# A change to a kernel

A Trainium2 kernel in Tile for eight cores. Each change is traced through the code before it is run; then its result is given, and at the end why.

## The inputs

From the reference program:

~~~python
kernel_name = 'mk_xattn_ffn_d2_seqx_r2_599342'
~~~

The reference program's inputs, by name, type and shape, before any split over the cores:

~~~text
x: bfloat16 [8, 100, 512]
ctx_1024: bfloat16 [8, 722, 512]
L0_xattn_w_q: bfloat16 [512, 512]
L0_xattn_w_k: bfloat16 [512, 512]
L0_xattn_w_v: bfloat16 [512, 512]
L0_xattn_w_o: bfloat16 [512, 512]
L0_ffn_gate_w: bfloat16 [8, 512]
L0_ffn_balance_bias: bfloat16 [8]
L0_ffn_w1: bfloat16 [8, 1024, 512]
L0_ffn_w2: bfloat16 [8, 512, 1024]
L1_xattn_Wq: bfloat16 [512, 512]
L1_xattn_bq: bfloat16 [512]
L1_xattn_Wk: bfloat16 [512, 512]
L1_xattn_bk: bfloat16 [512]
L1_xattn_Wv: bfloat16 [512, 512]
L1_xattn_bv: bfloat16 [512]
L1_xattn_Wo: bfloat16 [512, 512]
L1_xattn_bo: bfloat16 [512]
L1_ffn_Wg: bfloat16 [8, 512]
L1_ffn_ln_scale: bfloat16 [8, 512]
L1_ffn_ln_bias: bfloat16 [8, 512]
L1_ffn_W1: bfloat16 [8, 512, 128]
L1_ffn_b1: bfloat16 [8, 128]
L1_ffn_W2: bfloat16 [8, 128, 512]
L1_ffn_b2: bfloat16 [8, 512]
~~~

## The kernel

This version passes the check below.

~~~python
from concourse import mybir, bass
from concourse.masks import make_identity
BF = mybir.dt.bfloat16
F32 = mybir.dt.float32
U32 = mybir.dt.uint32
AF = mybir.ActivationFunctionType
OP = mybir.AluOpType
AX = mybir.AxisListType
ET = mybir.EngineType
CORES = ("core_a", "core_b", "hbm")
T = 100
D = 512
NK = 722
NKP = 768
KL = NK - 640
HK = 361
NH = 16
E = 8
GROUPS = [list(range(8))]
SCALE = 1.0 / (32.0 ** 0.5)
SHIFT = 32.0
SUM_LO, SUM_HI = 1e-28, 1e34
def input_shard_spec():
    return {
        "x": (CORES, None, None),
        "ctx_1024": (CORES, None, None),
        "L0_ffn_w1": (CORES, None, None),
        "L0_ffn_w2": (CORES, None, None),
    }
def kernel(tc, ins, outs):
    nc = tc.nc
    with tc.sbuf_pool(name="sb", bufs=1) as sb, \
         tc.sbuf_pool(name="rot", bufs=2) as rot, \
         tc.psum_pool(name="ps", bufs=1) as ps, \
         tc.manual_schedule(engines={ET.PE, ET.Activation, ET.DVE, ET.Pool}):
        body(tc, nc, ins, outs, sb, rot, ps)
def body(tc, nc, ins, outs, sb, rot, ps):
    def one(shape=(128, 512), dt=F32):
        return ps.tile(list(shape), dt, name="one", tag="one", bufs=3)
    def two():
        return ps.tile([128, 2, 512], F32, name="two", tag="two", bufs=2)
    turn_no = [0]
    def flat():
        turn_no[0] += 1
        return two()[:, 0, :] if turn_no[0] % 5 in (2, 4) else one()[:]
    def load_t(src, rows, name):
        t = sb.tile([128, src.shape[-1] // 128, rows], BF, name=name)
        nc.sync.dma_start_transpose(out=t[:], in_=src)
        return t
    ctx = ins["ctx_1024"]
    CA = 368
    ctxT = sb.tile([128, 4, NKP], BF, name="ctxT")
    nc.sync.dma_start_transpose(out=ctxT[:, :, 0:CA], in_=ctx[0, 0:CA, :])
    wk0 = [load_t(ins["L0_xattn_w_k"][0:256, :], 256, "wk0a")]
    xb = sb.tile([T, D], BF, name="xb")
    nc.scalar.dma_start(out=xb[:], in_=ins["x"][0])
    ct2 = sb.tile([2, D], BF, name="ct2")
    nc.scalar.dma_start(out=ct2[:], in_=ctx[0, 720:722, :])
    nc.sync.dma_start_transpose(out=ctxT[:, :, CA:720], in_=ctx[0, CA:720, :])
    wq0 = [load_t(ins["L0_xattn_w_q"][0:256, :], 256, "wq0a")]
    wk0.append(load_t(ins["L0_xattn_w_k"][256:512, :], 256, "wk0b"))
    wq0.append(load_t(ins["L0_xattn_w_q"][256:512, :], 256, "wq0b"))
    wv0 = load_t(ins["L0_xattn_w_v"][:, :], 512, "wv0")
    wo0 = load_t(ins["L0_xattn_w_o"][:, :], 512, "wo0")
    wv1 = load_t(ins["L1_xattn_Wv"][:, :], 512, "wv1")
    w1T = load_t(ins["L0_ffn_w1"][0], 1024, "w1T")
    w2T = load_t(ins["L0_ffn_w2"][0], 512, "w2T")
    wk1 = load_t(ins["L1_xattn_Wk"][:, :], 512, "wk1")
    wq1 = load_t(ins["L1_xattn_Wq"][:, :], 512, "wq1")
    wo1 = load_t(ins["L1_xattn_Wo"][:, :], 512, "wo1")
    W1f = sb.tile([128, E, 4, 128], BF, name="W1f")
    W2f = sb.tile([128, E, D], BF, name="W2f")
    nc.scalar.preload_act_table_set("natural_log_exp_and_others")
    ident = sb.tile([128, 128], BF, name="ident")
    make_identity(nc, ident[:])
    ones = sb.tile([128, 512], BF, name="ones")
    nc.vector.memset(ones[:], 1.0)
    nc.vector.memset(ctxT[:, :, NK:NKP], 0.0)
    pts = [sb.tile([128, 12, 128], BF, name=f"pt{i}") for i in range(6)]
    for t in pts:
        nc.vector.memset(t[:, :, T:128], 0.0)
    small = sb.tile([32, D], BF, name="small")
    for i, nm in enumerate(("L0_ffn_gate_w", "L1_ffn_Wg", "L1_ffn_ln_scale", "L1_ffn_ln_bias")):
        nc.gpsimd.dma_start(out=small[8 * i:8 * i + 8, :], in_=ins[nm][:, :])
    small2 = sb.tile([20, 128], BF, name="small2")
    for i, nm in enumerate(("L1_xattn_bq", "L1_xattn_bk", "L1_xattn_bv")):
        nc.gpsimd.dma_start(out=small2[4 * i:4 * i + 4, :], in_=ins[nm][:].rearrange("(a b) -> a b", b=128))
    nc.gpsimd.dma_start(out=small2[12:20, :], in_=ins["L1_ffn_b1"][:, :])
    k0, k1 = [sb.tile([128, 4, NKP], BF, name=n) for n in ("k0", "k1")]
    v0, v1 = [sb.tile([128, 6, NH, 33], BF, name=n) for n in ("v0", "v1")]
    for k in (k0, k1):
        nc.gpsimd.memset(k[:, :, NK:NKP], 0.0)
    for v in (v0, v1):
        nc.gpsimd.memset(v[:, :, :, 32:33], 1.0)
    bo_all = sb.tile([T, D], BF, name="bo_all")
    nc.gpsimd.dma_start(out=bo_all[:], in_=ins["L1_xattn_bo"][:].rearrange("(a b) -> a b", a=1).to_broadcast([T, D]))
    b2 = sb.tile([8, D], BF, name="b2")
    nc.gpsimd.dma_start(out=b2[:], in_=ins["L1_ffn_b2"][:, :])
    bal = sb.tile([1, E], BF, name="bal")
    nc.gpsimd.dma_start(out=bal[:], in_=ins["L0_ffn_balance_bias"][:].rearrange("(a b) -> a b", a=1))
    iota8 = sb.tile([T, E], F32, name="iota8")
    nc.gpsimd.iota(iota8[:], pattern=[[1, E]], base=0, channel_multiplier=0, allow_small_or_imprecise_dtypes=True)
    def warm(n):
        p = one()
        for i in range(n):
            nc.tensor.matmul(p[:], lhsT=ones[:, 0:128], rhs=ones[:], start=True, stop=True)
    def ln_stats(stats):
        mv = rot.tile([T, 2], F32, name="bnmv")
        nc.vector.bn_aggr(mv[:], stats[:].rearrange("p a b -> p (a b)"))
        lv = rot.tile([T, 1], F32, name="bnlv")
        nc.scalar.activation(lv[:], mv[:, 1:2], AF.Ln, bias=1e-5)
        rstd = rot.tile([T, 1], F32, name="rstd")
        nc.scalar.activation(rstd[:], lv[:], AF.Exp, scale=-0.5)
        return mv, rstd
    def ln_apply(src, mv, rstd, xh):
        nc.vector.tensor_scalar(xh[:], src, mv[:, 0:1], rstd[:], op0=OP.subtract, op1=OP.mult)
    def transpose_x(xh, xT, strided=False):
        p = one([128, 4, T], BF)
        for k in range(4):
            s = xh[:, bass.ds(k, 128, step=4)] if strided else xh[:, k * 128:(k + 1) * 128]
            nc.tensor.transpose(p[:, k, :], s, ident[0:T, 0:T])
        nc.vector.tensor_copy(xT[:], p[:])
    def q_piece(q, xT, w, wo, o, n, bias):
        p = one([128, n, T])
        for i in range(n):
            for k in range(4):
                nc.tensor.matmul(p[:, i, :], lhsT=w[:, k, wo + 128 * i:wo + 128 * i + 128], rhs=xT[:, k, :],
                                 start=(k == 0), stop=(k == 3))
        if bias is None:
            nc.vector.tensor_copy(q[:, o:o + n, :], p[:])
        else:
            nc.vector.tensor_tensor(q[:, o:o + n, :], p[:], bias[:, o:o + n].unsqueeze(2).to_broadcast([128, n, T]),
                                    op=OP.add)
    def k_mm(c, w, wo):
        p = one()
        for k in range(4):
            nc.tensor.matmul(p[:, 0:HK], lhsT=w[:, k, wo:wo + 128], rhs=ctxT[:, k, HK * c:HK * c + HK],
                             start=(k == 0), stop=(k == 3))
        return p
    def k_ev(kT, o, c, p, bias, eng):
        dst = kT[:, o, HK * c:HK * c + HK]
        if bias is None:
            nc.vector.tensor_copy(dst, p[:, 0:HK])
        elif eng == "act":
            nc.scalar.activation(dst, p[:, 0:HK], AF.Identity, bias=bias[:, o:o + 1])
        else:
            nc.vector.tensor_scalar(dst, p[:, 0:HK], bias[:, o:o + 1], None, op0=OP.add)
    def k_piece(kT, o, w, wo, bias, eng):
        for c in range(2):
            k_ev(kT, o, c, k_mm(c, w, wo), bias, eng)
    def v_mm(i, w, p=None, ks=range(4)):
        if p is None:
            p = one()
        for k in ks:
            nc.tensor.matmul(p[:], lhsT=ctxT[:, k, 128 * i:128 * i + 128], rhs=w[:, k, :], start=(k == 0),
                             stop=(k == 3))
        return p
    def v_ev(v, i, p, eng):
        dst = v[:, i, :, 0:32]
        src = p[:].rearrange("p (h d) -> p h d", d=32)
        if eng == "act":
            nc.scalar.copy(dst, src)
        else:
            nc.vector.tensor_copy(dst, src)
    class Attn:
        def __init__(self, l, qT, kT, v, w, resid, vbias, strided):
            self.l, self.qT, self.kT, self.v, self.w = l, qT, kT, v, w
            self.resid, self.vbias, self.strided = resid, vbias, strided
            self.oT = sb.tile([128, 4, T], BF, name="oT" + l)
            self.at = sb.tile([T, NH, 32], BF, name="at" + l)
            self.rec = sb.tile([T, NH], F32, name="rec" + l)
            self.xo = sb.tile([T, D], F32, name="xo" + l)
            self.xh = sb.tile([T, D], BF, name="xh" + l)
            self.xT = sb.tile([128, 4, T], BF, name="xT" + l)
        def scores(self, p, split=()):
            g, jj = p // 2, 2 * (p % 2)
            pt = pts[p % 6]
            banks, tiles = {}, {}
            for j in range(2):
                if j in split:
                    banks[j] = [one(), one()]
                else:
                    tiles[j] = two()
                    banks[j] = [tiles[j][:, c, :] for c in range(2)]
            for i in range(6):
                for j in range(2):
                    rows = slice(32 * (jj + j), 32 * (jj + j) + 32)
                    c, s = divmod(i, 3)
                    nc.tensor.matmul(banks[j][c][:, s * T:(s + 1) * T], lhsT=self.kT[rows, g, 128 * i:128 * i + 128],
                                     rhs=self.qT[rows, g, :], start=True, stop=True)
            for j in range(2):
                if j in split:
                    for c in range(2):
                        nc.scalar.activation(pt[:, 6 * j + 3 * c:6 * j + 3 * c + 3, 0:T],
                                             banks[j][c][:, 0:3 * T].rearrange("p (s t) -> p s t", s=3), AF.Exp,
                                             bias=-SHIFT, scale=SCALE)
                else:
                    nc.scalar.activation(pt[:, 6 * j:6 * j + 6, 0:T].rearrange("p (c s) t -> p c s t", c=2),
                                         tiles[j][:, :, 0:3 * T].rearrange("p c (s t) -> p c s t", s=3), AF.Exp,
                                         bias=-SHIFT, scale=SCALE)
        SEG = ((0, 8), (8, 12), (12, 16))
        def values(self, p):
            if p == 6:
                self.acc = one([128, 4, 33])
            elif p in (0, 4):
                self.acc = ps.tile([128, 8, 33], F32, name="acc", tag="acc", bufs=1)
            base = {0: 0, 1: 0, 2: 8, 3: 12}[p // 2] if p >= 4 else 0
            for j in range(2):
                h = 2 * p + j
                for i in range(6):
                    r = KL if i == 5 else 128
                    nc.tensor.matmul(self.acc[:, h - base, :], lhsT=pts[p % 6][0:r, 6 * j + i, :],
                                     rhs=self.v[0:r, i, h, :], start=(i == 0), stop=(i == 5))
        def normalize(self, seg):
            a, b = self.SEG[seg]
            o = self.acc
            nc.vector.reciprocal(self.rec[:, a:b], o[0:T, 0:b - a, 32])
            nc.vector.tensor_tensor(self.at[:, a:b, :], o[0:T, 0:b - a, 0:32],
                                    self.rec[:, a:b].unsqueeze(2).to_broadcast([T, b - a, 32]), op=OP.mult)
        def turn(self, g, n):
            p = one([128, n, T], BF)
            flat = self.at[:].rearrange("t h d -> t (h d)")
            for i in range(n):
                nc.tensor.transpose(p[:, i, :], flat[:, (g + i) * 128:(g + i + 1) * 128], ident[0:T, 0:T])
            dst = self.oT[:, g:g + n, :]
            if self.vbias is None:
                nc.vector.tensor_copy(dst, p[:])
            else:
                nc.vector.tensor_tensor(dst, p[:], self.vbias[:, g:g + n].unsqueeze(2).to_broadcast([128, n, T]),
                                        op=OP.add)
        def count(self):
            junk = rot.tile([T, NH], F32, name="junk")
            cnt = rot.tile([T, 2], F32, name="cnt")
            nc.vector.tensor_scalar(junk[:], self.rec[:], 1.0 / SUM_HI, 0.0, op0=OP.is_lt, op1=OP.add,
                                    accum_out=cnt[:, 0:1])
            nc.vector.tensor_scalar(junk[:], self.rec[:], 1.0 / SUM_LO, 0.0, op0=OP.is_gt, op1=OP.add,
                                    accum_out=cnt[:, 1:2])
            self.cb = rot.tile([T, 2], BF, name="cntb")
            nc.vector.tensor_copy(self.cb[:], cnt[:])
        def flag(self):
            p = one()
            for c in range(2):
                nc.tensor.matmul(p[0:1, 0:1], lhsT=ones[0:T, 0:1], rhs=self.cb[:, c:c + 1], start=(c == 0),
                                 stop=(c == 1))
            fl = sb.tile([1, 1], mybir.dt.int32, name="flag" + self.l)
            nc.vector.tensor_copy(fl[:], p[0:1, 0:1])
            return fl
        def o_start(self):
            self.ph = [two(), two()]
            for half in range(2):
                for n, r in enumerate(self.resid):
                    nc.tensor.matmul(self.ph[half][0:T, 0, 0:256], lhsT=ident[0:T, 0:T],
                                     rhs=r[:, 256 * half:256 * half + 256], start=(n == 0), stop=False)
        def o_part(self, g, half):
            cols = slice(256 * half, 256 * half + 256)
            nc.tensor.matmul(self.ph[half][0:T, 0, 0:256], lhsT=self.oT[:, g, :], rhs=self.w[:, g, cols],
                             start=False, stop=(g == 3))
        def o_first(self):
            self.o_start()
            for half in range(2):
                for g in range(2):
                    self.o_part(g, half)
        def o_second(self, gs=(2, 3)):
            self.stats = rot.tile([T, 2, 6], F32, name="bnst")
            for half in range(2):
                cols = slice(256 * half, 256 * half + 256)
                for g in gs:
                    self.o_part(g, half)
                p = self.ph[half][0:T, 0, 0:256]
                nc.vector.bn_stats(self.stats[:, half, :], p)
                nc.scalar.copy(self.xo[:, cols], p)
        def norm_a(self):
            self.mv, self.rstd = ln_stats(self.stats)
        def norm_b(self):
            ln_apply(self.xo[:], self.mv, self.rstd, self.xh)
        def norm_c(self):
            transpose_x(self.xh, self.xT, self.strided)
        def true_max(self):
            flat = self.at[:].rearrange("t h d -> t (h d)")
            with tc.For_i(0, 4) as g:
                gs = bass.ds(g, 1)
                qg = rot.tile([128, T], BF, name="qg_fb", bufs=1)
                kg = rot.tile([128, NK], BF, name="kg_fb", bufs=1)
                vg = rot.tile([128, 6, 4, 33], BF, name="vg_fb", bufs=1)
                ag = rot.tile([T, 128], BF, name="ag_fb", bufs=1)
                nc.vector.tensor_copy(qg[:], self.qT[:, gs, :].rearrange("p a t -> p (a t)"))
                nc.vector.tensor_copy(kg[:], self.kT[:, gs, 0:NK].rearrange("p a t -> p (a t)"))
                nc.vector.tensor_copy(vg[:], self.v[:, :, bass.ds(4 * g, 4), :])
                for j in range(4):
                    rows = slice(32 * j, 32 * j + 32)
                    p = two()
                    for c in range(2):
                        nc.tensor.matmul(p[0:T, c, 0:HK], lhsT=qg[rows, :], rhs=kg[rows, HK * c:HK * c + HK],
                                         start=True, stop=True)
                    nm = rot.tile([T, 1], F32, name="nm_fb")
                    nc.vector.tensor_reduce(out=nm[:], in_=p[0:T, :, 0:HK], axis=AX.XY, op=OP.max, negate=True)
                    nc.vector.tensor_scalar(nm[:], nm[:], SCALE, None, op0=OP.mult)
                    pr = rot.tile([T, NK], BF, name="pr_fb", bufs=1)
                    sm = rot.tile([T, 1], F32, name="sm_fb")
                    nc.scalar.activation(pr[:].rearrange("p (c t) -> p c t", c=2), p[0:T, :, 0:HK], AF.Exp,
                                         bias=nm[:], scale=SCALE, accum_out=sm[:])
                    nc.vector.reciprocal(sm[:], sm[:])
                    pT = one([128, 6, T], BF)
                    for i in range(6):
                        r = KL if i == 5 else 128
                        nc.tensor.transpose(pT[0:r, i, :], pr[:, 128 * i:128 * i + r], ident[0:T, 0:T])
                    pTs = rot.tile([128, 6, T], BF, name="pTs_fb", bufs=1)
                    nc.vector.tensor_copy(pTs[:, 0:5, :], pT[:, 0:5, :])
                    nc.vector.tensor_copy(pTs[0:KL, 5, :], pT[0:KL, 5, :])
                    o = one()
                    for i in range(6):
                        r = KL if i == 5 else 128
                        nc.tensor.matmul(o[0:T, 0:32], lhsT=pTs[0:r, i, :], rhs=vg[0:r, i, j, 0:32],
                                         start=(i == 0), stop=(i == 5))
                    nc.vector.tensor_scalar(ag[:, rows], o[0:T, 0:32], sm[:], None, op0=OP.mult)
                nc.vector.tensor_copy(flat[:, bass.ds(128 * g, 128)], ag[:])
            self.turn(0, 2)
            self.turn(2, 2)
            self.o_first()
            self.o_second()
            self.norm_a()
            self.norm_b()
        def fallback(self, fl):
            bad = nc.values_load(fl[0:1, 0:1], min_val=0, max_val=1 << 20, skip_runtime_bounds_check_because="count")
            with tc.If(bad != 0):
                self.true_max()
    warm(9)
    q0 = sb.tile([128, 4, T], BF, name="q0")
    xha = sb.tile([T, D], BF, name="xha")
    xTa = sb.tile([128, 4, T], BF, name="xTa")
    sta = rot.tile([T, 2, 6], F32, name="bnst")
    for c in range(2):
        nc.vector.bn_stats(sta[:, c, :], xb[:, 256 * c:256 * c + 256])
    mva, rsa = ln_stats(sta)
    ln_apply(xb[:], mva, rsa, xha)
    pk = [k_mm(0, wk0[0], 0), k_mm(0, wk0[0], 128)]
    pct = one([128, 4, 2], BF)
    for k in range(4):
        nc.tensor.transpose(pct[:, k, :], ct2[:, k * 128:(k + 1) * 128], ident[0:2, 0:2])
    nc.vector.tensor_copy(ctxT[:, :, 720:722], pct[:])
    k_ev(k0, 0, 0, pk[0], None, "dve")
    transpose_x(xha, xTa)
    k_ev(k0, 1, 0, pk[1], None, "dve")
    k_ev(k0, 0, 1, k_mm(1, wk0[0], 0), None, "dve")
    q_piece(q0, xTa, wq0[0], 0, 0, 2, None)
    k_ev(k0, 1, 1, k_mm(1, wk0[0], 128), None, "dve")
    a0 = Attn("0", q0, k0, v0, wo0, [xb], None, False)
    a0.scores(0)
    k_piece(k0, 2, wk0[1], 0, None, "dve")
    a0.scores(1)
    q_piece(q0, xTa, wq0[1], 0, 2, 2, None)
    k_ev(k0, 3, 0, k_mm(0, wk0[1], 128), None, "dve")
    a0.scores(2)
    k_ev(k0, 3, 1, k_mm(1, wk0[1], 128), None, "dve")
    v_ev(v0, 0, v_mm(0, wv0), "dve")
    a0.scores(3)
    for i in (1, 2):
        v_ev(v0, i, v_mm(i, wv0), "dve")
    a0.scores(4)
    for i in (3, 4):
        v_ev(v0, i, v_mm(i, wv0), "dve")
    a0.scores(5)
    v_ev(v0, 5, v_mm(5, wv0), "dve")
    p = one([128, 4, 32], BF)
    for k in range(4):
        nc.tensor.transpose(p[:, k, :], small[:, k * 128:(k + 1) * 128], ident[0:32, 0:32])
    smT = sb.tile([128, 4, 32], BF, name="smT")
    nc.scalar.copy(smT[:], p[:])
    p = one([128, 4, 32], BF)
    for k in range(4):
        nc.tensor.transpose(p[:, k, :], small[:, bass.ds(k, 128, step=4)], ident[0:32, 0:32])
    smTs = sb.tile([128, 4, 32], BF, name="smTs")
    nc.scalar.copy(smTs[:], p[:])
    p = one([128, 32], BF)
    nc.tensor.transpose(p[:, 0:20], small2[:], ident[0:20, 0:20])
    s2T = sb.tile([128, 20], F32, name="s2T")
    nc.scalar.copy(s2T[:], p[:, 0:20])
    a0.values(0)
    a0.values(1)
    a0.scores(6)
    a0.values(2)
    a0.values(3)
    a0.normalize(0)
    v_ev(v1, 0, v_mm(0, wv1), "dve")
    a0.scores(7)
    a0.values(4)
    a0.values(5)
    a0.turn(0, 2)
    a0.normalize(1)
    a0.values(6)
    a0.o_first()
    a0.values(7)
    a0.normalize(2)
    a0.turn(2, 1)
    for half in range(2):
        a0.o_part(2, half)
    a0.turn(3, 1)
    a0.count()
    pv = v_mm(1, wv1, None, (0, 1))
    a0.o_second((3,))
    v_mm(1, wv1, pv, (2, 3))
    a0.norm_a()
    v_ev(v1, 1, pv, "act")
    fl0 = a0.flag()
    a0.norm_b()
    v_ev(v1, 2, v_mm(2, wv1), "act")
    a0.fallback(fl0)
    a0.norm_c()
    x1, xT1 = a0.xo, a0.xT
    xall = sb.tile([128, E, 4 * T], BF, name="xall")
    with tc.collective(replica_groups=GROUPS, shared_outs=[xall[:]], sems=1) as cc:
        (recv,) = cc.sems
        inc = cc.remote_dma_broadcast_einops(xall[:], xT1[:].rearrange("p k t -> p (k t)"), remote_sem=recv,
                                             repeat="R p f -> S p R f")
        cc.wait_inc(recv, inc, acquire=[xall[:]])
    lg0 = sb.tile([T, E], F32, name="lg0")
    p = one()
    for k in range(4):
        nc.tensor.matmul(p[0:T, 0:E], lhsT=xT1[:, k, :], rhs=smT[:, k, 0:8], start=(k == 0), stop=False)
    nc.tensor.matmul(p[0:T, 0:E], lhsT=ones[0:1, 0:T], rhs=bal[:], start=False, stop=True)
    nc.vector.tensor_copy(lg0[:], p[0:T, 0:E])
    m8 = sb.tile([T, 8], F32, name="m8")
    i8 = sb.tile([T, 8], U32, name="i8")
    nc.vector.max_with_indices(m8[:], i8[:], lg0[:])
    ex = sb.tile([T, 2], F32, name="ex")
    nc.scalar.activation(ex[:], m8[:, 0:2], AF.Exp, scale=-1.0)
    i8f = sb.tile([T, 8], F32, name="i8f")
    nc.vector.tensor_copy(i8f[:], i8[:])
    sg = sb.tile([T, 2], F32, name="sg")
    nc.vector.tensor_scalar(sg[:], ex[:], 1.0, None, op0=OP.add)
    nc.vector.reciprocal(sg[:], sg[:])
    den = sb.tile([T, 1], F32, name="den")
    nc.vector.tensor_scalar(den[:], sg[:, 0:1], sg[:, 1:2], 1e-6, op0=OP.add, op1=OP.add)
    nc.vector.reciprocal(den[:], den[:])
    nc.vector.tensor_scalar(sg[:], sg[:], den[:], None, op0=OP.mult)
    c0 = sb.tile([T, E], F32, name="c0")
    c1 = sb.tile([T, E], F32, name="c1")
    nc.vector.tensor_scalar(c0[:], iota8[:], i8f[:, 0:1], sg[:, 0:1], op0=OP.is_equal, op1=OP.mult)
    nc.vector.tensor_scalar(c1[:], iota8[:], i8f[:, 1:2], sg[:, 1:2], op0=OP.is_equal, op1=OP.mult)
    combb = sb.tile([T, E], BF, name="combb")
    nc.vector.tensor_tensor(combb[:], c0[:], c1[:], op=OP.add)
    for i in (3, 4, 5):
        v_ev(v1, i, v_mm(i, wv1), "act")
    def spread(src, dst_of):
        for c in range(2):
            p = one()
            for e in range(4 * c, 4 * c + 4):
                nc.tensor.matmul(p[:, (e % 4) * T:(e % 4 + 1) * T], lhsT=src[:, e:e + 1].to_broadcast([T, 128]),
                                 rhs=ident[0:T, 0:T], start=True, stop=True)
            dst_of(c, p[:, 0:4 * T].rearrange("p (e t) -> p e t", t=T))
    xav = xall[:].rearrange("p r (k t) -> p r k t", k=4)
    hT = sb.tile([128, 8, 800], BF, name="hT")
    def h_piece(m):
        for c in range(2):
            p = flat()
            for k in range(4):
                nc.tensor.matmul(p[:, 0:400], lhsT=w1T[:, k, m * 128:(m + 1) * 128],
                                 rhs=xav[:, 4 * c:4 * c + 4, k, :], start=(k == 0), stop=(k == 3))
            nc.scalar.activation(hT[:, m, 400 * c:400 * c + 400], p[:, 0:400], AF.Silu)
    h_piece(0)
    nc.scalar.dma_start(out=W1f[:], in_=ins["L1_ffn_W1"].rearrange("e (p k) h -> p e k h", k=4))
    h_piece(1)
    cb = sb.tile([128, E, T], BF, name="cb")
    spread(combb, lambda c, p: nc.vector.tensor_copy(cb[:, 4 * c:4 * c + 4, :], p))
    cball = sb.tile([128, E, T], BF, name="cball")
    with tc.collective(replica_groups=GROUPS, shared_outs=[cball[:]], sems=1) as cc:
        (recv,) = cc.sems
        inc = cc.remote_dma_broadcast_einops(cball[:], cb[:], remote_sem=recv, rearrange="R p S t -> S p R t")
        cc.wait_inc(recv, inc, acquire=[cball[:]])
    W1s = sb.tile([128, E, 4, 128], BF, name="W1s")
    lnsb = sb.tile([128, E, 4], BF, name="lnsb")
    nc.gpsimd.tensor_copy(lnsb[:], smTs[:, :, 16:24].rearrange("p k e -> p e k"))
    for e in range(E):
        nc.gpsimd.tensor_tensor(W1s[:, e], W1f[:, e], lnsb[:, e, :].unsqueeze(2).to_broadcast([128, 4, 128]),
                                op=OP.mult)
    for m in range(2, 8):
        h_piece(m)
        if m == 4:
            nc.scalar.dma_start(out=W2f[:], in_=ins["L1_ffn_W2"].rearrange("e h d -> h e d"))
    nc.scalar.preload_act_table_set("natural_log_exp_and_others")
    def split(src, l):
        hi = sb.tile([T, D], BF, name="hi" + l)
        lo = sb.tile([T, D], BF, name="lo" + l)
        nc.vector.tensor_copy(hi[:], src[:])
        nc.vector.tensor_tensor(lo[:], src[:], hi[:], op=OP.subtract)
        return [hi, lo]
    x1s = split(x1, "1")
    x2 = sb.tile([T, D], F32, name="x2")
    st2 = rot.tile([T, 4, 6], F32, name="bnst2")
    def y_piece(dt, yT, slot):
        for c in range(2):
            p = flat()
            for m in range(8):
                nc.tensor.matmul(p[:, 0:400], lhsT=w2T[:, m, dt * 128:(dt + 1) * 128],
                                 rhs=hT[:, m, 400 * c:400 * c + 400], start=(m == 0), stop=(m == 7))
            nc.vector.tensor_tensor(yT[:, 4 * c:4 * c + 4, slot, :],
                                    p[:, 0:400].rearrange("p (s t) -> p s t", t=T),
                                    cball[:, 4 * c:4 * c + 4, :], op=OP.mult)
    def send_back(yT, yall):
        with tc.collective(replica_groups=GROUPS, shared_outs=[yall[:]], sems=1) as cc:
            (recv,) = cc.sems
            inc = cc.remote_dma_broadcast_einops(yall[:].rearrange("p r k t -> p r (k t)"),
                                                 yT[:].rearrange("p r k t -> p r (k t)"), remote_sem=recv,
                                                 rearrange="R p S f -> S p R f")
            cc.wait_inc(recv, inc, acquire=[yall[:]])
    def combine(yall, dts):
        p = one()
        cols = slice(dts[0] * 128, (dts[-1] + 1) * 128)
        n = 128 * len(dts)
        for i, r in enumerate(x1s):
            nc.tensor.matmul(p[0:T, 0:n], lhsT=ident[0:T, 0:T], rhs=r[:, cols], start=(i == 0), stop=False)
        for s, dt in enumerate(dts):
            for e in range(E):
                nc.tensor.matmul(p[0:T, s * 128:(s + 1) * 128], lhsT=yall[:, e, s, :], rhs=ident[:],
                                 start=False, stop=(e == E - 1 and dt == dts[-1]))
        for s, dt in enumerate(dts):
            nc.vector.bn_stats(st2[:, dt, :], p[0:T, s * 128:(s + 1) * 128])
        nc.scalar.copy(x2[:, cols], p[0:T, 0:n])
    parts = ((0, 1, 2), (3,))
    yTs = [sb.tile([128, E, len(d), T], BF, name=f"yT{i}") for i, d in enumerate(parts)]
    yalls = [sb.tile([128, E, len(d), T], BF, name=f"yall{i}") for i, d in enumerate(parts)]
    for s, dt in enumerate(parts[0]):
        y_piece(dt, yTs[0], s)
    send_back(yTs[0], yalls[0])
    y_piece(3, yTs[1], 0)
    send_back(yTs[1], yalls[1])
    kb = s2T[:, 4:8]
    def k1_half(o, c, eng):
        k_ev(k1, o, c, k_mm(c, wk1, 128 * o), kb, eng)
    def hidden_bias(es):
        for e in es:
            for k in range(4):
                nc.tensor.matmul(phb[:, e:e + 1], lhsT=W1f[:, e, k, :], rhs=smTs[:, k, 24 + e:25 + e],
                                 start=(k == 0), stop=(k == 3))
    combine(yalls[0], parts[0])
    k1_half(0, 0, "dve")
    combine(yalls[1], parts[1])
    xhb = sb.tile([T, D], BF, name="xhb")
    xTb = sb.tile([128, 4, T], BF, name="xTb")
    mvb, rsb = ln_stats(st2)
    k1_half(0, 1, "act")
    ln_apply(x2[:], mvb, rsb, xhb)
    k1_half(1, 0, "act")
    transpose_x(xhb, xTb)
    phb = one()
    hidden_bias(range(4))
    q1 = sb.tile([128, 4, T], BF, name="q1")
    q_piece(q1, xTb, wq1, 0, 0, 2, s2T[:, 0:4])
    hidden_bias(range(4, 8))
    hbT = sb.tile([128, E], BF, name="hbT")
    nc.vector.tensor_tensor(hbT[:], phb[:, 0:E], s2T[:, 12:20], op=OP.add)
    bvf = s2T[:, 8:12]
    a1 = Attn("1", q1, k1, v1, wo1, None, bvf, True)
    a1.scores(0)
    q_piece(q1, xTb, wq1, 256, 2, 2, s2T[:, 0:4])
    a1.scores(1, (0,))
    k1_half(1, 1, "dve")
    a1.scores(2, (1,))
    nc.vector.tensor_tensor(a1.xo[:], x2[:], bo_all[:], op=OP.add)
    a1.resid = split(a1.xo, "2")
    a1.values(0)
    k1_half(2, 0, "dve")
    a1.scores(3)
    a1.values(1)
    k1_half(2, 1, "dve")
    a1.scores(4, (0,))
    a1.values(2)
    k1_half(3, 0, "dve")
    a1.scores(5, (1,))
    a1.values(3)
    k1_half(3, 1, "dve")
    a1.normalize(0)
    a1.scores(6)
    p = one([128, 128], BF)
    nc.tensor.transpose(p[0:E, :], hbT[:], ident[:])
    hb = sb.tile([E, 128], BF, name="hb")
    nc.vector.tensor_copy(hb[:], p[0:E, :])
    oneh = sb.tile([E, E, T], BF, name="oneh")
    nc.vector.tensor_copy(oneh[:], ident[0:E, 0:E].unsqueeze(2).to_broadcast([E, E, T]))
    a1.values(4)
    a1.turn(0, 2)
    a1.scores(7, (0,))
    a1.values(5)
    a1.normalize(1)
    a1.o_first()
    a1.values(6)
    a1.turn(2, 1)
    a1.values(7)
    a1.normalize(2)
    for half in range(2):
        a1.o_part(2, half)
    warm(2)
    a1.turn(3, 1)
    a1.count()
    warm(1)
    a1.o_second((3,))
    fl1 = a1.flag()
    a1.norm_a()
    a1.norm_b()
    warm(7)
    a1.fallback(fl1)
    a1.norm_c()
    x3, xT3 = a1.xo, a1.xT
    gl = sb.tile([128, E, T], BF, name="gl")
    gm = sb.tile([128, E, T], BF, name="gm")
    phs = [one(), one()]
    for c in range(2):
        nc.tensor.matmul(phs[c][:, 0:400], lhsT=hb[:], rhs=oneh[:, 4 * c:4 * c + 4, :], start=True, stop=False)
    p = one()
    for k in range(4):
        nc.tensor.matmul(p[0:T, 0:E], lhsT=xT3[:, k, :], rhs=smTs[:, k, 8:16], start=(k == 0), stop=(k == 3))
    lg1 = sb.tile([T, E], F32, name="lg1")
    nc.vector.tensor_copy(lg1[:], p[0:T, 0:E])
    n8 = sb.tile([T, 8], F32, name="n8")
    j8 = sb.tile([T, 8], U32, name="j8")
    nc.vector.max_with_indices(n8[:], j8[:], lg1[:])
    sel = sb.tile([T, E], BF, name="sel")
    nc.vector.tensor_scalar(sel[:], iota8[:], j8[:, 0:1], None, op0=OP.is_equal)
    def hidden(c):
        p = phs[c]
        for e in range(4 * c, 4 * c + 4):
            for k in range(4):
                nc.tensor.matmul(p[:, (e % 4) * T:(e % 4 + 1) * T], lhsT=W1s[:, e, k, :], rhs=xT3[:, k, :],
                                 start=False, stop=(k == 3 and e == 4 * c + 3))
        nc.scalar.activation(gl[:, 4 * c:4 * c + 4, :].rearrange("p e t -> p (e t)"), p[:, 0:400], AF.Gelu)
    hidden(0)
    pst = two()[:].rearrange("p a b -> p (a b)").bitcast(BF)
    nc.tensor.transpose(pst[0:E, 0:T], sel[:], ident[0:T, 0:T])
    selT = sb.tile([E, T], BF, name="selT")
    nc.vector.tensor_copy(selT[:], pst[0:E, 0:T])
    pms = []
    for c in range(2):
        p = one() if c == 0 else ps.tile([128, 512], F32, name="acc", tag="acc", bufs=1)
        for e in range(4 * c, 4 * c + 4):
            nc.tensor.matmul(p[:, (e % 4) * T:(e % 4 + 1) * T], lhsT=sel[:, e:e + 1].to_broadcast([T, 128]),
                             rhs=ident[0:T, 0:T], start=True, stop=True)
        pms.append(p[:, 0:4 * T].rearrange("p (e t) -> p e t", t=T))
    hidden(1)
    for c in range(2):
        cs = slice(4 * c, 4 * c + 4)
        nc.vector.tensor_tensor(gm[:, cs, :], pms[c], gl[:, cs, :], op=OP.mult)
    HD = D // 2
    po = [two()[:, 0, :], two()[:, 0, :]]
    for half in range(2):
        nc.tensor.matmul(po[half][0:T, 0:HD], lhsT=selT[:], rhs=b2[:, half * HD:(half + 1) * HD], start=True,
                         stop=False)
    for half in range(2):
        for c in range(2):
            for e in range(4 * c, 4 * c + 4):
                nc.tensor.matmul(po[half][0:T, 0:HD], lhsT=gm[:, e, :], rhs=W2f[:, e, half * HD:(half + 1) * HD],
                                 start=False, stop=(e == E - 1))
    x4 = [sb.tile([T, HD], BF, name=f"x4{half}") for half in range(2)]
    oall = [sb.tile([128, E, HD], BF, name=f"oall{half}") for half in range(2)]
    with tc.collective(replica_groups=GROUPS, shared_outs=[o[0:T] for o in oall], sems=2) as cc:
        incs = []
        for half in range(2):
            nc.vector.tensor_tensor(x4[half][:], po[half][0:T, 0:HD], x3[:, half * HD:(half + 1) * HD], op=OP.add)
            incs.append(cc.remote_dma_broadcast_einops(oall[half][0:T], x4[half][:], remote_sem=cc.sems[half],
                                                       repeat="R p f -> S p R f"))
        for half in range(2):
            cc.wait_inc(cc.sems[half], incs[half], acquire=[oall[half][0:T]])
    for half, eng in enumerate((nc.sync, nc.scalar)):
        cols = slice(half * HD, (half + 1) * HD)
        eng.dma_start(out=outs[0][:, :, cols].rearrange("r p f -> p r f"), in_=oall[half][0:T])
~~~

## The check

Each version is built for the chip and then run in the instruction-level simulator with its race detector on. The run must end, and the outputs must be finite and agree with the reference within bounds. A version can fail by a data race, a semaphore race, a deadlock, NaN or inf, wrong values, a read of memory that it has not written, or a refusal by the build. The simulator fills memory that was never written with NaN and refuses most reads of bytes that still belong to an earlier tile. Tile gives a tile its slot at its first write; tiles of one tag take their slots in the order in which the code first writes them, while other ready work may be reordered; a deadlock over slots is found when the kernel is built.

## Change 1, to the kernel above

~~~diff
--- before.py
+++ after.py
@@ -71,6 +71,8 @@
     W1f = sb.tile([128, E, 4, 128], BF, name="W1f")
     W2f = sb.tile([128, E, D], BF, name="W2f")
     nc.scalar.preload_act_table_set("natural_log_exp_and_others")
+    mhalf = sb.tile([128, 1], F32, name="mhalf")
+    nc.gpsimd.memset(mhalf[:], -0.5)
     ident = sb.tile([128, 128], BF, name="ident")
     make_identity(nc, ident[:])
     ones = sb.tile([128, 512], BF, name="ones")
@@ -107,18 +109,29 @@
     def ln_stats(stats):
         mv = rot.tile([T, 2], F32, name="bnmv")
         nc.vector.bn_aggr(mv[:], stats[:].rearrange("p a b -> p (a b)"))
-        lv = rot.tile([T, 1], F32, name="bnlv")
-        nc.scalar.activation(lv[:], mv[:, 1:2], AF.Ln, bias=1e-5)
         rstd = rot.tile([T, 1], F32, name="rstd")
-        nc.scalar.activation(rstd[:], lv[:], AF.Exp, scale=-0.5)
+        ve = rot.tile([T, 1], F32, name="bnve")
+        nc.vector.tensor_scalar(ve[:], mv[:, 1:2], 1e-5, None, op0=OP.add)
+        nc.gpsimd.tensor_tensor(rstd[:], ve[:], mhalf[0:T, :], op=OP.pow)
         return mv, rstd
-    def ln_apply(src, mv, rstd, xh):
-        nc.vector.tensor_scalar(xh[:], src, mv[:, 0:1], rstd[:], op0=OP.subtract, op1=OP.mult)
+    def ln_apply(src, mv, rstd, xh, parts=2):
+        n = D // parts
+        for c in range(parts):
+            cols = slice(n * c, n * c + n)
+            nc.vector.tensor_scalar(xh[:, cols], src[:, cols], mv[:, 0:1], rstd[:], op0=OP.subtract, op1=OP.mult)
+    def transpose_half(xh, xT, c):
+        p = one([128, 2, T], BF)
+        for k in range(2):
+            nc.tensor.transpose(p[:, k, :], xh[:, (2 * c + k) * 128:(2 * c + k + 1) * 128], ident[0:T, 0:T])
+        nc.vector.tensor_copy(xT[:, 2 * c:2 * c + 2, :], p[:])
     def transpose_x(xh, xT, strided=False):
+        if not strided:
+            for c in range(2):
+                transpose_half(xh, xT, c)
+            return
         p = one([128, 4, T], BF)
         for k in range(4):
-            s = xh[:, bass.ds(k, 128, step=4)] if strided else xh[:, k * 128:(k + 1) * 128]
-            nc.tensor.transpose(p[:, k, :], s, ident[0:T, 0:T])
+            nc.tensor.transpose(p[:, k, :], xh[:, bass.ds(k, 128, step=4)], ident[0:T, 0:T])
         nc.vector.tensor_copy(xT[:], p[:])
     def q_piece(q, xT, w, wo, o, n, bias):
         p = one([128, n, T])
@@ -131,9 +144,10 @@
         else:
             nc.vector.tensor_tensor(q[:, o:o + n, :], p[:], bias[:, o:o + n].unsqueeze(2).to_broadcast([128, n, T]),
                                     op=OP.add)
-    def k_mm(c, w, wo):
-        p = one()
-        for k in range(4):
+    def k_mm(c, w, wo, p=None, ks=range(4)):
+        if p is None:
+            p = one()
+        for k in ks:
             nc.tensor.matmul(p[:, 0:HK], lhsT=w[:, k, wo:wo + 128], rhs=ctxT[:, k, HK * c:HK * c + HK],
                              start=(k == 0), stop=(k == 3))
         return p
@@ -166,7 +180,8 @@
         def __init__(self, l, qT, kT, v, w, resid, vbias, strided):
             self.l, self.qT, self.kT, self.v, self.w = l, qT, kT, v, w
             self.resid, self.vbias, self.strided = resid, vbias, strided
-            self.oT = sb.tile([128, 4, T], BF, name="oT" + l)
+            self.oT = sb.tile([128, 4, 128], BF, name="oT" + l)
+            nc.gpsimd.memset(self.oT[:, :, T:128], 0.0)
             self.at = sb.tile([T, NH, 32], BF, name="at" + l)
             self.rec = sb.tile([T, NH], F32, name="rec" + l)
             self.xo = sb.tile([T, D], F32, name="xo" + l)
@@ -222,43 +237,36 @@
             flat = self.at[:].rearrange("t h d -> t (h d)")
             for i in range(n):
                 nc.tensor.transpose(p[:, i, :], flat[:, (g + i) * 128:(g + i + 1) * 128], ident[0:T, 0:T])
-            dst = self.oT[:, g:g + n, :]
+            dst = self.oT[:, g:g + n, 0:T]
             if self.vbias is None:
                 nc.vector.tensor_copy(dst, p[:])
             else:
                 nc.vector.tensor_tensor(dst, p[:], self.vbias[:, g:g + n].unsqueeze(2).to_broadcast([128, n, T]),
                                         op=OP.add)
         def count(self):
-            junk = rot.tile([T, NH], F32, name="junk")
-            cnt = rot.tile([T, 2], F32, name="cnt")
-            nc.vector.tensor_scalar(junk[:], self.rec[:], 1.0 / SUM_HI, 0.0, op0=OP.is_lt, op1=OP.add,
-                                    accum_out=cnt[:, 0:1])
-            nc.vector.tensor_scalar(junk[:], self.rec[:], 1.0 / SUM_LO, 0.0, op0=OP.is_gt, op1=OP.add,
-                                    accum_out=cnt[:, 1:2])
-            self.cb = rot.tile([T, 2], BF, name="cntb")
-            nc.vector.tensor_copy(self.cb[:], cnt[:])
+            self.cb = rot.tile([T, 2, NH], BF, name="cntb")
+            nc.gpsimd.tensor_scalar(self.cb[:, 0, :], self.rec[:], 1.0 / SUM_HI, None, op0=OP.is_lt)
+            nc.gpsimd.tensor_scalar(self.cb[:, 1, :], self.rec[:], 1.0 / SUM_LO, None, op0=OP.is_gt)
         def flag(self):
             p = one()
-            for c in range(2):
-                nc.tensor.matmul(p[0:1, 0:1], lhsT=ones[0:T, 0:1], rhs=self.cb[:, c:c + 1], start=(c == 0),
-                                 stop=(c == 1))
+            nc.tensor.matmul(p[0:1, 0:2 * NH], lhsT=ones[0:T, 0:1], rhs=self.cb[:].rearrange("t a h -> t (a h)"),
+                             start=True, stop=True)
             fl = sb.tile([1, 1], mybir.dt.int32, name="flag" + self.l)
-            nc.vector.tensor_copy(fl[:], p[0:1, 0:1])
+            nc.vector.tensor_reduce(out=fl[:], in_=p[0:1, 0:2 * NH], axis=AX.X, op=OP.max)
             return fl
         def o_start(self):
             self.ph = [two(), two()]
             for half in range(2):
                 for n, r in enumerate(self.resid):
-                    nc.tensor.matmul(self.ph[half][0:T, 0, 0:256], lhsT=ident[0:T, 0:T],
+                    nc.tensor.matmul(self.ph[half][:, 0, 0:256], lhsT=ident[0:T, :],
                                      rhs=r[:, 256 * half:256 * half + 256], start=(n == 0), stop=False)
         def o_part(self, g, half):
             cols = slice(256 * half, 256 * half + 256)
-            nc.tensor.matmul(self.ph[half][0:T, 0, 0:256], lhsT=self.oT[:, g, :], rhs=self.w[:, g, cols],
+            nc.tensor.matmul(self.ph[half][:, 0, 0:256], lhsT=self.oT[:, g, :], rhs=self.w[:, g, cols],
                              start=False, stop=(g == 3))
-        def o_first(self):
-            self.o_start()
-            for half in range(2):
-                for g in range(2):
+        def o_parts(self, gs):
+            for g in gs:
+                for half in range(2):
                     self.o_part(g, half)
         def o_second(self, gs=(2, 3)):
             self.stats = rot.tile([T, 2, 6], F32, name="bnst")
@@ -272,7 +280,7 @@
         def norm_a(self):
             self.mv, self.rstd = ln_stats(self.stats)
         def norm_b(self):
-            ln_apply(self.xo[:], self.mv, self.rstd, self.xh)
+            ln_apply(self.xo[:], self.mv, self.rstd, self.xh, 1 if self.strided else 2)
         def norm_c(self):
             transpose_x(self.xh, self.xT, self.strided)
         def true_max(self):
@@ -316,7 +324,8 @@
                 nc.vector.tensor_copy(flat[:, bass.ds(128 * g, 128)], ag[:])
             self.turn(0, 2)
             self.turn(2, 2)
-            self.o_first()
+            self.o_start()
+            self.o_parts((0, 1))
             self.o_second()
             self.norm_a()
             self.norm_b()
@@ -388,23 +397,21 @@
     a0.turn(0, 2)
     a0.normalize(1)
     a0.values(6)
-    a0.o_first()
     a0.values(7)
     a0.normalize(2)
+    a0.count()
     a0.turn(2, 1)
-    for half in range(2):
-        a0.o_part(2, half)
+    a0.o_start()
+    a0.o_parts((0,))
     a0.turn(3, 1)
-    a0.count()
-    pv = v_mm(1, wv1, None, (0, 1))
+    a0.o_parts((1, 2))
     a0.o_second((3,))
-    v_mm(1, wv1, pv, (2, 3))
+    fl0 = a0.flag()
+    v_ev(v1, 1, v_mm(1, wv1), "act")
     a0.norm_a()
-    v_ev(v1, 1, pv, "act")
-    fl0 = a0.flag()
+    a0.fallback(fl0)
     a0.norm_b()
     v_ev(v1, 2, v_mm(2, wv1), "act")
-    a0.fallback(fl0)
     a0.norm_c()
     x1, xT1 = a0.xo, a0.xT
     xall = sb.tile([128, E, 4 * T], BF, name="xall")
@@ -441,13 +448,13 @@
     nc.vector.tensor_tensor(combb[:], c0[:], c1[:], op=OP.add)
     for i in (3, 4, 5):
         v_ev(v1, i, v_mm(i, wv1), "act")
-    def spread(src, dst_of):
-        for c in range(2):
-            p = one()
-            for e in range(4 * c, 4 * c + 4):
-                nc.tensor.matmul(p[:, (e % 4) * T:(e % 4 + 1) * T], lhsT=src[:, e:e + 1].to_broadcast([T, 128]),
-                                 rhs=ident[0:T, 0:T], start=True, stop=True)
-            dst_of(c, p[:, 0:4 * T].rearrange("p (e t) -> p e t", t=T))
+    def spread(src, c, p):
+        for e in range(4 * c, 4 * c + 4):
+            nc.tensor.matmul(p[:, (e % 4) * T:(e % 4 + 1) * T], lhsT=src[:, e:e + 1].to_broadcast([T, 128]),
+                             rhs=ident[0:T, 0:T], start=True, stop=True)
+        return p[:, 0:4 * T].rearrange("p (e t) -> p e t", t=T)
+    def acc_bank():
+        return ps.tile([128, 512], F32, name="acc", tag="acc", bufs=1)
     xav = xall[:].rearrange("p r (k t) -> p r k t", k=4)
     hT = sb.tile([128, 8, 800], BF, name="hT")
     def h_piece(m):
@@ -459,9 +466,11 @@
             nc.scalar.activation(hT[:, m, 400 * c:400 * c + 400], p[:, 0:400], AF.Silu)
     h_piece(0)
     nc.scalar.dma_start(out=W1f[:], in_=ins["L1_ffn_W1"].rearrange("e (p k) h -> p e k h", k=4))
-    h_piece(1)
     cb = sb.tile([128, E, T], BF, name="cb")
-    spread(combb, lambda c, p: nc.vector.tensor_copy(cb[:, 4 * c:4 * c + 4, :], p))
+    for c in range(2):
+        nc.vector.tensor_copy(cb[:, 4 * c:4 * c + 4, :], spread(combb, c, acc_bank()))
+        if c == 0:
+            h_piece(1)
     cball = sb.tile([128, E, T], BF, name="cball")
     with tc.collective(replica_groups=GROUPS, shared_outs=[cball[:]], sems=1) as cc:
         (recv,) = cc.sems
@@ -478,11 +487,11 @@
         if m == 4:
             nc.scalar.dma_start(out=W2f[:], in_=ins["L1_ffn_W2"].rearrange("e h d -> h e d"))
     nc.scalar.preload_act_table_set("natural_log_exp_and_others")
-    def split(src, l):
+    def split(src, l, eng=nc.vector):
         hi = sb.tile([T, D], BF, name="hi" + l)
         lo = sb.tile([T, D], BF, name="lo" + l)
-        nc.vector.tensor_copy(hi[:], src[:])
-        nc.vector.tensor_tensor(lo[:], src[:], hi[:], op=OP.subtract)
+        eng.tensor_copy(hi[:], src[:])
+        eng.tensor_tensor(lo[:], src[:], hi[:], op=OP.subtract)
         return [hi, lo]
     x1s = split(x1, "1")
     x2 = sb.tile([T, D], F32, name="x2")
@@ -533,7 +542,7 @@
                 nc.tensor.matmul(phb[:, e:e + 1], lhsT=W1f[:, e, k, :], rhs=smTs[:, k, 24 + e:25 + e],
                                  start=(k == 0), stop=(k == 3))
     combine(yalls[0], parts[0])
-    k1_half(0, 0, "dve")
+    k1_half(0, 0, "act")
     combine(yalls[1], parts[1])
     xhb = sb.tile([T, D], BF, name="xhb")
     xTb = sb.tile([128, 4, T], BF, name="xTb")
@@ -541,64 +550,63 @@
     k1_half(0, 1, "act")
     ln_apply(x2[:], mvb, rsb, xhb)
     k1_half(1, 0, "act")
-    transpose_x(xhb, xTb)
-    phb = one()
-    hidden_bias(range(4))
+    transpose_half(xhb, xTb, 0)
+    transpose_half(xhb, xTb, 1)
+    pk = k_mm(1, wk1, 128, None, (0, 1))
     q1 = sb.tile([128, 4, T], BF, name="q1")
     q_piece(q1, xTb, wq1, 0, 0, 2, s2T[:, 0:4])
-    hidden_bias(range(4, 8))
-    hbT = sb.tile([128, E], BF, name="hbT")
-    nc.vector.tensor_tensor(hbT[:], phb[:, 0:E], s2T[:, 12:20], op=OP.add)
+    k_ev(k1, 1, 1, k_mm(1, wk1, 128, pk, (2, 3)), kb, "dve")
     bvf = s2T[:, 8:12]
     a1 = Attn("1", q1, k1, v1, wo1, None, bvf, True)
     a1.scores(0)
     q_piece(q1, xTb, wq1, 256, 2, 2, s2T[:, 0:4])
     a1.scores(1, (0,))
-    k1_half(1, 1, "dve")
+    k1_half(2, 0, "dve")
     a1.scores(2, (1,))
-    nc.vector.tensor_tensor(a1.xo[:], x2[:], bo_all[:], op=OP.add)
-    a1.resid = split(a1.xo, "2")
+    nc.gpsimd.tensor_tensor(a1.xo[:], x2[:], bo_all[:], op=OP.add)
+    a1.resid = split(a1.xo, "2", nc.gpsimd)
     a1.values(0)
-    k1_half(2, 0, "dve")
+    k1_half(2, 1, "dve")
     a1.scores(3)
     a1.values(1)
-    k1_half(2, 1, "dve")
+    k1_half(3, 0, "dve")
     a1.scores(4, (0,))
     a1.values(2)
-    k1_half(3, 0, "dve")
+    k1_half(3, 1, "dve")
     a1.scores(5, (1,))
     a1.values(3)
-    k1_half(3, 1, "dve")
     a1.normalize(0)
     a1.scores(6)
-    p = one([128, 128], BF)
-    nc.tensor.transpose(p[0:E, :], hbT[:], ident[:])
-    hb = sb.tile([E, 128], BF, name="hb")
-    nc.vector.tensor_copy(hb[:], p[0:E, :])
+    phb = one()
+    hidden_bias(range(8))
+    hbT = sb.tile([128, E], BF, name="hbT")
+    nc.vector.tensor_tensor(hbT[:], phb[:, 0:E], s2T[:, 12:20], op=OP.add)
     oneh = sb.tile([E, E, T], BF, name="oneh")
-    nc.vector.tensor_copy(oneh[:], ident[0:E, 0:E].unsqueeze(2).to_broadcast([E, E, T]))
+    nc.gpsimd.tensor_copy(oneh[:], ident[0:E, 0:E].unsqueeze(2).to_broadcast([E, E, T]))
     a1.values(4)
     a1.turn(0, 2)
     a1.scores(7, (0,))
     a1.values(5)
     a1.normalize(1)
-    a1.o_first()
+    p = one([128, 128], BF)
+    nc.tensor.transpose(p[0:E, :], hbT[:], ident[:])
+    hb = sb.tile([E, 128], BF, name="hb")
+    nc.vector.tensor_copy(hb[:], p[0:E, :])
     a1.values(6)
-    a1.turn(2, 1)
     a1.values(7)
     a1.normalize(2)
-    for half in range(2):
-        a1.o_part(2, half)
-    warm(2)
+    a1.count()
+    a1.turn(2, 1)
+    a1.o_start()
+    a1.o_parts((0,))
     a1.turn(3, 1)
-    a1.count()
-    warm(1)
+    a1.o_parts((1, 2))
     a1.o_second((3,))
     fl1 = a1.flag()
     a1.norm_a()
+    a1.fallback(fl1)
     a1.norm_b()
-    warm(7)
-    a1.fallback(fl1)
+    warm(4)
     a1.norm_c()
     x3, xT3 = a1.xo, a1.xT
     gl = sb.tile([128, E, T], BF, name="gl")
@@ -624,31 +632,25 @@
                                  start=False, stop=(k == 3 and e == 4 * c + 3))
         nc.scalar.activation(gl[:, 4 * c:4 * c + 4, :].rearrange("p e t -> p (e t)"), p[:, 0:400], AF.Gelu)
     hidden(0)
+    hidden(1)
+    pms = [spread(sel, 0, one()[:]), spread(sel, 1, acc_bank()[:])]
     pst = two()[:].rearrange("p a b -> p (a b)").bitcast(BF)
     nc.tensor.transpose(pst[0:E, 0:T], sel[:], ident[0:T, 0:T])
     selT = sb.tile([E, T], BF, name="selT")
-    nc.vector.tensor_copy(selT[:], pst[0:E, 0:T])
-    pms = []
-    for c in range(2):
-        p = one() if c == 0 else ps.tile([128, 512], F32, name="acc", tag="acc", bufs=1)
-        for e in range(4 * c, 4 * c + 4):
-            nc.tensor.matmul(p[:, (e % 4) * T:(e % 4 + 1) * T], lhsT=sel[:, e:e + 1].to_broadcast([T, 128]),
-                             rhs=ident[0:T, 0:T], start=True, stop=True)
-        pms.append(p[:, 0:4 * T].rearrange("p (e t) -> p e t", t=T))
-    hidden(1)
     for c in range(2):
         cs = slice(4 * c, 4 * c + 4)
         nc.vector.tensor_tensor(gm[:, cs, :], pms[c], gl[:, cs, :], op=OP.mult)
+        if c == 0:
+            nc.vector.tensor_copy(selT[:], pst[0:E, 0:T])
     HD = D // 2
     po = [two()[:, 0, :], two()[:, 0, :]]
     for half in range(2):
         nc.tensor.matmul(po[half][0:T, 0:HD], lhsT=selT[:], rhs=b2[:, half * HD:(half + 1) * HD], start=True,
                          stop=False)
-    for half in range(2):
-        for c in range(2):
-            for e in range(4 * c, 4 * c + 4):
-                nc.tensor.matmul(po[half][0:T, 0:HD], lhsT=gm[:, e, :], rhs=W2f[:, e, half * HD:(half + 1) * HD],
-                                 start=False, stop=(e == E - 1))
+    for c, half in ((0, 0), (0, 1), (1, 0), (1, 1)):
+        for e in range(4 * c, 4 * c + 4):
+            nc.tensor.matmul(po[half][0:T, 0:HD], lhsT=gm[:, e, :], rhs=W2f[:, e, half * HD:(half + 1) * HD],
+                             start=False, stop=(e == E - 1))
     x4 = [sb.tile([T, HD], BF, name=f"x4{half}") for half in range(2)]
     oall = [sb.tile([128, E, HD], BF, name=f"oall{half}") for half in range(2)]
     with tc.collective(replica_groups=GROUPS, shared_outs=[o[0:T] for o in oall], sems=2) as cc:
~~~

### Trace

**Step 1. The hunks, in order.**
- `mhalf` [128,1] F32 in SBUF, Pool memset to -0.5.
- `ln_stats`: Ln/Exp replaced by DVE add into `ve` (rot tag `bnve`) and Pool `pow` into `rstd`.
- `ln_apply` runs in column parts. `transpose_half` takes one `one` bank of [128,2,T]. `transpose_x` splits when not strided.
- `k_mm` takes `p` and `ks`.
- `oT` widened to 128 columns, pad zeroed by Pool. `turn` writes `0:T`.
- `count` writes 0/1 marks `cb` [T,2,NH] on Pool. `flag` does one matmul and a DVE max into int32.
- `o_start`/`o_part` write all 128 PSUM rows. `o_first` becomes `o_parts`.
- `norm_b` passes a part count. `true_max` calls `o_start` and `o_parts((0, 1))`.
- Layer 0 tail reordered: `norm_a`, `fallback(fl0)`, `norm_b`, `norm_c`.
- `spread` takes its bank. `acc_bank` uses tag `acc`, bufs=1. `h_piece(1)` moves between the two spreads.
- `split` takes an engine. The k1 halves shift earlier. `hidden_bias` and `hb` move later.
- Layer 1 tail reordered the same way: `norm_a`, `fallback(fl1)`, `norm_b`, `warm(4)`, `norm_c`.
- Final part: `hidden(1)` earlier, `spread` for `pms`, the `selT` copy between the two `gm` products, loop order `(c, half)`.

**Step 2. `mhalf` and the power.** Who writes `mhalf` before `rstd`? `nc.gpsimd.memset(mhalf[:], -0.5)` covers 128 rows and precedes on the same queue; rows 0:100 are read, and each Q7 core reads its own partitions. All operands are SBUF F32 [100,1], so Pool's lack of a PSUM port is not touched. Whether Pool accepts `OP.pow` for two tensors is something the Trainium skill does not say; a small chance of refusal stays. The value (var+1e-5)^-0.5 equals the old one.

**Step 3. Halved normalise and transpose.** parts=2 gives n=256: columns 0:256, then 256:512. `transpose_half` c=0 takes k=0,1, columns 0:128 and 128:256; c=1 takes 256:384 and 384:512, into `xT` 0:2 and 2:4. All 512 columns and four blocks are covered. Layer 1's `a1` is strided and keeps the full bank path with parts 1.

**Step 4. Padded output projection.** `ident[0:T, :]` is [100,128] as lhsT, so rows 100..127 of the bank get zeros. `oT[:, g, :]` has 128 columns: 0:100 come from `turn` and 100:128 from the memset in `__init__`, before any use. The first residual matmul carries start over all four quadrants, and later matmuls write the same 128 rows. Each half has its own `two` tile, so no second start clears an open group. Readers use 0:T only.

**Step 5. Order inside the tail.** Does each `o_part` follow its `turn`? `turn(0,2)` gives g=0,1, `turn(2,1)` g=2, and `turn(3,1)` g=3. The order is part 0, then 1 and 2, then `o_second((3,))` with stop at g=3. Every g occurs once per half.

**Step 6. Marks and flag.** `rec` is complete after `normalize(2)`, then `count` reads it on Pool. `cb[:, 0, :]` and `cb[:, 1, :]` fill all 32 columns. The matmul has K=100, M=1, N=32, and the max over 32 counts is non-zero exactly when some mark is set. An int32 output of a max of integers loses nothing.

**Step 7. The moved fallback.** The tail now reads `a0.norm_a()`, `a0.fallback(fl0)`, `a0.norm_b()`. Which tiles does the last `norm_b` read? It is `ln_apply(self.xo[:], self.mv, self.rstd, self.xh, ...)`, so it reads whatever Python objects the attributes name when that line is traced.

`fallback` traces `self.true_max()` inside `with tc.If(bad != 0):`. Python executes that body while building, whatever `bad` will be at run time. `true_max` still ends with `self.norm_a()` and `self.norm_b()`, and `norm_a` does `self.mv, self.rstd = ln_stats(self.stats)`. `ln_stats` makes fresh `bnmv`, `bnve` and `rstd` tiles, so both attributes are rebound to tiles whose only writes, `bn_aggr` and the Pool power, are in the conditional block.

**Step 8. Slots by hand.** `rot` has bufs=2. First writes of `bnmv`: `mva` takes slot 0, layer 0's `norm_a` slot 1, and the conditional `norm_a` slot 0 again, once `mva` is released. `rstd` goes the same way. After the If, `norm_b` reads the third tile.

With `bad` = 0 the body is skipped and the third tile is never written. Slot 0 then holds `mva` and `rsa`, statistics of the input `xb`, not of the post-attention `xo`. Is there a write outside the If? None: the good statistics in slot 1 have lost their name. In the earlier order `norm_b` preceded the fallback and nothing after it read `mv` or `rstd`, so the rebinding did no harm.

**Step 9. Is the branch taken?** It needs a sum outside 1e-28..1e34. exp(-32) is about 1e-14, and times 722 keys about 1e-11, so ordinary scores stay well inside the window. The branch is expected to be skipped. A taken branch would supply the tiles and hide the fault.

**Step 10. Layer 1.** `a1.norm_a()`, `a1.fallback(fl1)`, `a1.norm_b()` repeat the pattern, but layer 0 is met first.

**Step 11. k1 and open groups.** scores(2) and (3) use g=1, whose halves come from `k1_half(1, 0)` and the `pk` pair, both before `scores(0)`. g=2 is filled before `scores(4)`, and g=3 before `scores(6)`. `pk` stays open in one bank while `q_piece` uses another; three `one` slots suffice.

**Step 12. Spreads.** The first `acc_bank` is read by a DVE copy, and the second waits for that copy, which depends on nothing later. `hb` is written long before `phs`.

**Step 13. Closing section slots.** `phs` plus the lg1 bank fill three `one` slots; `pms[0]` takes the freed lg1 bank. `pst`, `po[0]` and `po[1]` share two `two` slots. `po[1]` needs the `selT` copy, which follows `gm` c=0 on DVE; that needs Gelu 0 and `pms[0]`, both earlier on PE. No cycle. The `(c, half)` order still stops at e=7 in each half.

**Step 14. Weighing.** The skipped-branch read of `self.mv` and `self.rstd` occurs on every schedule when the flag is zero. Those bytes belong to the earlier `mva`/`rsa` tiles, so the simulator should refuse the read; were it let through, wrong values would follow. Refusal of the Pool power is only possible. The forecast is a read of a tile not written, at layer 0's `norm_b`.

Verdict before the run: it reads memory that it has not written, or goes out of bounds (chance of passing: 5 in 100).

### Result

The version read memory that it had not written, or went out of bounds.

~~~text
concourse.bass_interp.WorkerFailure: Worker process crashed during simulation: 1 (exit code 1), 2 (exit code 1), 3 (exit code 1), 4 (exit code 1), 5 (exit code 1), 6 (exit code 1), 7 (exit code 1), 8 (exit code 1)
Worker 1 raised RuntimeError: Attempt to read data for sbuf tensor bnmv_804 (id: 85) accessed memory that's potentially conflicting with
- bnmv_203 (line 110, id: 46)
(The other workers' errors are in this exception's `raised`, and on stderr.)
~~~

## Trying a fix

Steps 7 and 8 found it: bnmv_804 is likely the conditional tile that layer 0's later `norm_b` names, and bnmv_203, made at line 110, likely the earlier `mva` in its slot. The taken branch must refill the unconditional tiles; curing `true_max` mends both layers and keeps the new order.

~~~diff
--- before.py
+++ after.py
@@ -327,7 +327,10 @@
             self.o_start()
             self.o_parts((0, 1))
+            mv, rstd = self.mv, self.rstd
             self.o_second()
             self.norm_a()
-            self.norm_b()
+            nc.vector.tensor_copy(mv[:], self.mv[:])
+            nc.vector.tensor_copy(rstd[:], self.rstd[:])
+            self.mv, self.rstd = mv, rstd
         def fallback(self, fl):
             bad = nc.values_load(fl[0:1, 0:1], min_val=0, max_val=1 << 20, skip_runtime_bounds_check_because="count")
~~~

After either path `norm_b` reads the tiles that `norm_a` wrote before the If; a taken branch refreshes them by two copies. Two `bnmv` and two `rstd` slots hold the saved tile and the conditional one, because the statistics before them have had their last read. No SBUF is added. Layer 1 is mended by the same lines. A fault in the later, still unrun sections is the main remaining risk. Chance of passing: 85 in 100.

The patched version passed the check.

The run confirms that giving both names back to the tiles written before the If closes the read in both layers; the patched version was not run on a chip. The patch cures the fault and keeps `fallback` ahead of `norm_b`. Dropping the arm's own `norm_b` gives up nothing, since the outer one follows. By step 9 the arm is expected to be skipped, so its two copies are not proven by this run.

## Why change 1 failed

The rule that decides the case comes from the code and the check: a tile written only in a skipped arm must not be read after it. The same rebinding line stands in the passing kernel, where `norm_b()` preceded `fallback` and nothing after the arm read either name. By the code, a chip that ran the failing version and skipped the arm would normalise `xo` with stale statistics: wrong values (not run).

The trace in hindsight. The forecast was right, and by the real cause: steps 7 and 8 decided it, and the refusal agrees with the slot that step 8 worked out. Step 13 slips in calling Gelu 0 earlier on PE: it is an `nc.scalar.activation`, and only the matmuls that feed it run on PE, which leaves its finding of no cycle standing.

Step 2 left open whether Pool takes `OP.pow`: the build accepted it, since the run reached the simulator. Step 9 expected a skipped branch, and the refusal fits that. Step 10's layer 1 copy of the fault was not reached in the failing run; the patched version mends both layers through `true_max`. Steps 11 to 13 found no slot cycle, and the build reported no deadlock.

To carry over. When a read is moved past a conditional block, check whether tracing that block rebinds the Python name it reads to a tile written only inside the arm.
